# A change to a kernel

A Trainium2 kernel in Tile. Each change is traced through the code before it is run; then its result is given, and at the end why.

## The inputs

From the reference program:

~~~python
kernel_name = 'mk_gnn_resnorm_d1_gnn_r8_2c994b'
~~~

The reference program's inputs, by name, type and shape:

~~~text
x: float32 [6250, 64]
src: int32 [206250]
dst: int32 [206250]
edge_attr_64: float32 [206250, 64]
L0_gnn_u: float32 [1, 16]
L0_gnn_W1a: float32 [128, 128]
L0_gnn_b1a: float32 [128]
L0_gnn_W1b: float32 [64, 128]
L0_gnn_b1b: float32 [64]
L0_gnn_W2a: float32 [128, 128]
L0_gnn_b2a: float32 [128]
L0_gnn_W2b: float32 [64, 128]
L0_gnn_b2b: float32 [64]
L0_gnn_Wr: float32 [64, 128]
L0_gnn_br: float32 [64]
~~~

## The kernel

This version passes the check below. Parts that the changes do not touch are left out, as marked.

~~~python
import math
from contextlib import ExitStack
import concourse.bass as bass
import concourse.tile as tile
from concourse import mybir
from concourse._compat import with_exitstack
from concourse.masks import make_identity
F32 = mybir.dt.float32
F32R = mybir.dt.float32r
BF16 = mybir.dt.bfloat16
I32 = mybir.dt.int32
U16 = mybir.dt.uint16
# ... lines 13 to 19 left out
SUB = 4
# ... lines 21 to 41 left out
):
    nc = tc.nc
    N, D = x.shape
    H = w1aT.shape[1]
    E = src.shape[0]
    NT = E // P
    NB = N // P + 1
    assert E % P == 0 and N % P != 0 and 2 * D == P and H == P
    NS = -(-(NT + NB) // (RUNS * RED)) * RUNS * RED
    RUN = NS // RUNS
    NPAD = NS - NT
    W = D + 2
    const = ctx.enter_context(tc.tile_pool(name="const", bufs=1))
# ... lines 55 to 71 left out
    before = const.tile([P, P], F32, name="before")
    nc.vector.tensor_scalar(before, diff_i, 0.0, None, op0=ALU.is_gt)
# ... lines 74 to 86 left out
    def load(ap, name):
        t = const.tile(list(ap.shape), F32, name=name)
        nc.scalar.dma_start(t, ap)
        return t
    def column(ap, name):
        t = const.tile([ap.shape[0], 1], F32, name=name)
        nc.scalar.dma_start(t, ap.rearrange("(p o) -> p o", o=1))
        return t
    def row(ap, name):
        t = const.tile([P, ap.shape[0]], F32, name=name)
        nc.scalar.dma_start(t, bass.AP(tensor=ap.tensor, offset=ap.offset, ap=[[0, P], [1, ap.shape[0]]]))
# ... lines 98 to 137 left out
    with tc.tile_pool(name="sort", bufs=1) as sp, tc.tile_pool(name="sort_ps", bufs=1, space=PSUM) as spp:
# ... lines 139 to 160 left out
        tiles = sp.tile([P, NB], F32, name="tiles")
# ... lines 162 to 174 left out
        nc.vector.scalar_tensor_tensor(pads, tiles, float(P), total, op0=ALU.mult, op1=ALU.subtract)
# ... lines 176 to 190 left out
        for r in range(RUNS - 1):
            end = float((r + 1) * RUN - 1)
            nc.vector.tensor_scalar(cross[:, r, :], last, end, None, op0=ALU.is_gt)
            nc.vector.scalar_tensor_tensor(
                cross[:, r, :], starts, end, cross[:, r, :], op0=ALU.is_le, op1=ALU.mult
# ... lines 196 to 203 left out
    with (
        tc.tile_pool(name="slot", bufs=2) as slp,
        tc.tile_pool(name="slot1", bufs=1) as slp1,
# ... lines 207 to 217 left out
            slot = slp1.tile([P, n], F32, name="slot", padded_shape=[P, CH * GRP])
# ... lines 219 to 283 left out
    NF = N // P
# ... lines 285 to 302 left out
            oh = rp.tile([P, RUNS, RED, P], F32, name="oh")
# ... lines 304 to 312 left out
                for r in range(RUNS):
                    nc.tensor.matmul(ps[:, r, :], oh[:, r, j, :], rt[:, r, j, : D + 1], start=True, stop=True)
                if was is None:
                    nc.vector.tensor_copy(acc[:, :, j, :], ps)
                else:
                    for r in range(RUNS):
                        t = r * RUN + t0 + j
                        nc.vector.scalar_tensor_tensor(
                            acc[:, r, j, :], was[:, r, :], keep[:, t : t + 1], ps[:, r, :],
                            op0=ALU.mult, op1=ALU.add,
                        )
                was = acc[:, :, j, :]
            nc.scalar.dma_start(sums_v[:, :, t0 : t0 + RED, :], acc)
        nc.vector.tensor_copy(ends_at, was)
    with (
        tc.tile_pool(name="node1", bufs=1) as n1,
        tc.tile_pool(name="nw", bufs=3) as nw,
        tc.tile_pool(name="nw_ps", bufs=2, space=PSUM) as nps,
    ):
        for b in range(NB):
            nc.gpsimd.indirect_dma_start(
                out=agg[:, b, :],
                out_offset=None,
                in_=sums,
                in_offset=bass.IndirectOffsetOnAxis(ap=lastidx[:, b : b + 1], axis=0),
            )
        for r in range(RUNS - 1):
            part = n1.tile([P, NB, D + 1], F32, name="part")
            nc.vector.tensor_tensor(
                part,
                ends_at[:, r : r + 1, :].to_broadcast([P, NB, D + 1]),
                cross[:, r, :, None].to_broadcast([P, NB, D + 1]),
                op=ALU.mult,
            )
            nc.vector.tensor_add(agg, agg, part)
        xb = n1.tile([P, NB, D], F32, name="xb")
        nc.vector.tensor_add(xb, zin[:, :, :D], br_t[:, None, :].to_broadcast([P, NB, D]))
        rc = n1.tile([P, NB], F32, name="rc")
        y = n1.tile([P, NB, D], F32, name="y")
        mv = n1.tile([P, NB, 2], F32, name="mv")
        for b0 in range(0, NB, SUB):
            n = min(SUB, NB - b0)
            bs = slice(b0, b0 + n)
            nc.vector.tensor_scalar(rc[:, bs], agg[:, bs, D], 1.0, None, op0=ALU.max)
            nc.vector.reciprocal(rc[:, bs], rc[:, bs])
            nc.vector.tensor_tensor(
                zin[:, bs, D:], agg[:, bs, :D], rc[:, bs, None].to_broadcast([P, n, D]), op=ALU.mult
            )
            tr = nps.tile([P, SUB * P], F32, name="ntr")
            for j in range(n):
                nc.tensor.transpose(tr[:, j * P : (j + 1) * P], zin[:, b0 + j, :], ident)
            zT = nw.tile([P, SUB * P], F32, name="zT")
            nc.vector.tensor_copy(zT[:, : n * P], tr[:, : n * P])
            p1 = nps.tile([P, SUB * P], F32, name="np1")
            nc.tensor.matmul(p1[:, : n * P], w2a_t, zT[:, : n * P], start=True, stop=True)
            z1 = nw.tile([P, SUB * P], F32, name="z1")
            nc.scalar.activation(z1[:, : n * P], p1[:, : n * P], AF.Relu, bias=b2a_t)
            p2 = nps.tile([D, SUB * P], F32, name="np2")
            nc.tensor.matmul(p2[:, : n * P], w2b_t, z1[:, : n * P], start=True, stop=True)
            z2 = nw.tile([D, SUB * P], F32, name="z2")
            nc.scalar.activation(z2[:, : n * P], p2[:, : n * P], AF.Identity, bias=b2b_t)
            p3 = nps.tile([P, SUB, D], F32, name="np3")
            for j in range(n):
                js = slice(j * P, (j + 1) * P)
                nc.tensor.matmul(p3[:, j, :], z2[:, js], wrz_t, start=True, stop=False)
                nc.tensor.matmul(p3[:, j, :], zT[:D, js], wrx_t, start=False, stop=True)
            nc.vector.tensor_add(y[:, bs, :], p3[:, :n, :], xb[:, bs, :])
            st = nw.tile([P, SUB, 6], F32, name="st")
            for j in range(n):
                nc.vector.bn_stats(st[:, j, :], y[:, b0 + j, :])
                nc.vector.bn_aggr(mv[:, b0 + j, :], st[:, j, :])
        rstd = n1.tile([P, NB], F32, name="rstd")
        nc.scalar.activation(rstd, mv[:, :, 1], AF.Sqrt, bias=eps)
        nc.vector.reciprocal(rstd, rstd)
        for b in range(NB):
            nc.vector.tensor_scalar(
                y[:, b, :], y[:, b, :], mv[:, b, 0:1], rstd[:, b : b + 1], op0=ALU.subtract, op1=ALU.mult
            )
        nc.sync.dma_start(out[: NF * P].rearrange("(b p) f -> p b f", p=P), y[:, :NF, :])
        nc.sync.dma_start(out[NF * P :], y[:REM, NF, :])
# ... lines 393 to 399 stand in the diff
FULL = ((3, 6, 9, 12), (1,), ())
BIG = 2.0**20
LATE = 3
# ... lines 403 to 409 stand in the diff
SPREAD = 4.8
EARLY = 30
# ... lines 412 to 418 stand in the diff
OVERS = 6
PACED = range(PRE, 123)
SIDES, ENATS, CHUNK = 2, 2, 2
NODES = 8
BANK = 512
def order_of(ngr):
    return [i * STEP % ngr for i in range(ngr)]
@with_exitstack
def fast_path(
    ctx: ExitStack,
    tc: tile.TileContext,
    flag: bass.AP,
    xT: bass.AP,
    srcT: bass.AP,
    dst: bass.AP,
    first: bass.AP,
    edgeT: bass.AP,
    edgeJ: bass.AP,
    dstJ: bass.AP,
    w1b: bass.AP,
    w2b: bass.AP,
    w1aT: bass.AP,
    b1a: bass.AP,
    w1bT: bass.AP,
    b1b: bass.AP,
    w2aT: bass.AP,
    b2a: bass.AP,
    w2bT: bass.AP,
    b2b: bass.AP,
    wrT: bass.AP,
    br: bass.AP,
    out: bass.AP,
):
    nc = tc.nc
    D, N = xT.shape
    H = w1aT.shape[1]
    NT = srcT.shape[1]
    E = NT * P
    NB = N // P + 1
    NGR = NT // NG
    REM = N - (NB - 1) * P
    NE = len(EPOCHS)
    W = H + 2
    BLK = NG
    HALF = -(-NB // 2)
    COLS = BLK + JOINS
    T = COLS + 1
    MAIN, MID = WHOLE * SLOTS, (NB - WHOLE) * SLOTS
    FIXED = MAIN + MID
    SORTED = FIXED + SPARE
    PITCH = SORTED + SORTED % 2
    Q = MAIN
    JT = JOINS * JOIN
    assert JOIN * WHOLE == JOIN * SPARE == 2 * JOIN * MID == Q and Q + 2 == P
    WIDE = D + WIN
    AGAIN = (JOIN_FROM + OVER + EPOCHS[0]) // 2
    order = order_of(NGR)
    assert NT % NG == 0 and NGR == sum(EPOCHS) and HEAD % BLK == 0 and sorted(order) == list(range(NGR))
    class Epoch:
        pass
    class Step:
        def __init__(self, epoch, at, lo, hi, last=False):
            self.epoch, self.at, self.lo, self.hi, self.last = epoch, at, lo, hi, last
    def joined(k):
        if not JOIN_FROM <= k < JOIN_TO:
            return 0
        return JOINS - (k % MIX == 0)
    def direct(k):
        return BLK - JOIN * joined(k)
    def over(k):
        return joined(k - OVER) if k >= OVER else 0
    def counted(k):
        return direct(k) + over(k)
    def past_slots(nodes):
        mean = P * nodes * (1 / N - 1 / E)
        at, first, second = math.exp(-mean), 0.0, 0.0
        for i in range(8 * SLOTS):
            more = max(0, i - SLOTS)
            first, second = first + more * at, second + more * more * at
            at *= mean / (i + 1)
# ... lines 499 to 505 left out
        tiles = sum(direct(k) for k in blks)
# ... lines 507 to 519 left out
    epochs, at_blk = [], 0
    for e, n in enumerate(EPOCHS):
        ep_ = Epoch()
        ep_.first, ep_.end = at_blk, at_blk + n
        at_blk += n
        blks = range(ep_.first, ep_.end)
        taken = order[ep_.first : ep_.end]
# ... lines 527 to 532 left out
        ep_.most = [most_of(b) for b in range(NB)]
        ep_.cap = [-(-int(sum(m)) // P) for m in ep_.most]
        ep_.low = by_bin(low_of(0, n, ep_.first), low_of(NB - 1, n, ep_.first))
        ep_.steps, lo = [], by_bin(0, 0)
        for t in FULL[e]:
            at = next(k for k in range(n) if low_of(0, k, ep_.first) >= t)
            hi_ = by_bin(t, low_of(NB - 1, at, ep_.first))
            ep_.steps.append(Step(ep_, ep_.first + at, lo, hi_))
            lo = hi_
        assert all(a <= b for a, b in zip(lo, ep_.low))
        ep_.full = [*ep_.steps]
        if e == 0:
            mid = [(a + c) // 2 for a, c in zip(lo, ep_.cap)]
            ep_.steps.append(Step(ep_, ep_.end, lo, mid, True))
            lo = mid
        ep_.steps.append(Step(ep_, ep_.end, lo, ep_.cap, True))
        epochs.append(ep_)
    steps = [st for ep_ in epochs for st in ep_.steps]
    fixed = Epoch()
    fixed.name, fixed.first, fixed.end = "fixed", JOIN_FROM, JOIN_TO
    fixed.steps, lo = [], by_bin(0, 0)
    NSORT = JOIN * NJOIN
    GROUPS = -(-NSORT // P)
    for i in range(GROUPS):
        at = next(k for k in range(JOIN_TO + 1) if join_at[k] * JOIN >= min(P * (i + 1), NSORT))
        hi_ = by_bin((i + 1) * SLOTS, (i + 1) * SLOTS)
        fixed.steps.append(Step(fixed, at, lo, hi_))
        lo = hi_
    for ep_ in epochs:
        ep_.name, ep_.stride, ep_.top = "", max(ep_.cap) * P, ep_.cap
    PADT = 2
    const = ctx.enter_context(tc.tile_pool(name="fconst", bufs=1))
    dram = ctx.enter_context(tc.tile_pool(name="fdram", bufs=1, space=DRAM))
    for e, ep_ in enumerate(epochs):
        ep_.trash = P * sum(over(k) for k in range(ep_.first, ep_.end))
        ep_.empty = P * sum(over(k) for k in range(ep_.first, min(AGAIN, ep_.end)))
        assert max(ep_.empty, ep_.trash - ep_.empty) <= P * 255 or ep_.first > 0
        ep_.rows = dram.tile([ep_.trash + NB * ep_.stride, W], F32, name=f"rows{e}")
# ... lines 571 to 587 left out
    def load(ap, name):
        t = const.tile(list(ap.shape), F32, name=name)
        nc.sync.dma_start(t, ap)
        return t
    def column(ap, name):
        t = const.tile([ap.shape[0], 1], F32, name=name)
# ... lines 594 to 619 left out
    for e, ep_ in enumerate(epochs):
        ep_.tot = const.tile([P, 2 * HALF], F32, name=f"tot{e}")
# ... lines 622 to 629 left out
        of = tmp_i.rearrange("p (k t) -> p k t", t=BLK)
# ... lines 631 to 637 left out
    nc.vector.tensor_scalar(mvs[:, :, W + 1], mvs[:, :, H], float(epochs[0].trash), None, op0=ALU.mult)
    nc.vector.scalar_tensor_tensor(
        mvs[:, :, W + 1], mvs[:, :, W], float(epochs[0].stride), mvs[:, :, W + 1], op0=ALU.mult, op1=ALU.add
# ... lines 641 to 648 left out
        tc.tile_pool(name="oh", bufs=3) as ohp,
        tc.tile_pool(name="slotp", bufs=1, space=PSUM) as slpp,
        tc.tile_pool(name="hps", bufs=1, space=PSUM) as hpp,
    ):
        class Places:
            def __init__(self, n):
                self.free = [hpp.tile([P, BANK], F32, name=f"h_ps{i}") for i in range(n)]
            def tile(self, shape, dtype, name, hold=False):
# ... lines 657 to 659 left out
                if len(shape) == 2:
                    return place[:, : shape[1]]
                return place[:, : shape[1] * shape[2]].rearrange("p (a b) -> p a b", b=shape[2])
            def kept(self, shape):
                return self.free[0], self.tile(shape, F32, "h_ps", hold=True)
# ... lines 665 to 667 left out
        slp = by_slot.enter_context(tc.tile_pool(name="slot", bufs=2))
        slp1 = by_slot.enter_context(tc.tile_pool(name="slot1", bufs=1))
        slm = by_slot.enter_context(tc.tile_pool(name="joinp", bufs=4))
# ... lines 671 to 680 left out
        class Top:
# ... lines 682 to 684 left out
            def tile(self, shape, dtype, name):
                return self.pool.tile(shape, dtype, name=name)
# ... lines 687 to 723 left out
        def load_x(c):
            b0 = c * TILES
            n = min(TILES, NB - b0)
            have = min(N, (b0 + n) * P) - b0 * P
            x_of[c] = ohp.tile([P, TILES, P], F32, name="oh")
            x = x_of[c].rearrange("p b q -> p (b q)")
            if have < n * P:
                nc.vector.memset(x[:D, have : n * P], 0.0)
            nc.sync.dma_start(x_of[c][D : D + 1, :n, :], ones[:1, None, :].to_broadcast([1, n, P]))
            nc.sync.dma_start(x[:D, :have], xT[:, b0 * P : b0 * P + have])
# ... lines 734 to 741 left out
        def load_places():
            nc.sync.dma_start(dst_j, dstJ)
            nc.sync.dma_start(base_j, first.rearrange("(o g) -> o g", o=1).to_broadcast([P, NGR]))
        def joined_places():
            at_j = hp.tile([P, NGR], F32, name="h_ps")
            nc.vector.tensor_scalar(at_j, base_j, float(N - WIN), None, op0=ALU.min)
            nc.vector.tensor_tensor(
                rel_j, dst_j.rearrange("p (k t) -> p k t", t=JT), at_j[:, :, None].to_broadcast([P, NGR, JT]),
                op=ALU.subtract,
            )
# ... lines 752 to 759 left out
        def y_rows(c):
            b_hi = min(NB, (c + 1) * TILES)
            for b0 in range(c * TILES, b_hi, SUB):
                n = min(SUB, b_hi - b0)
                ps = hp.tile([P, SUB, H], F32, name="h_ps")
                for j in range(n):
                    b = b0 + j
                    nc.tensor.matmul(
                        ps[:, j, :], x_of[c][: D + 1, b - c * TILES, :], w1x_t, start=True, stop=True
# ... lines 769 to 784 left out
        on = words.bitcast(BF16)
# ... lines 786 to 798 left out
        less_ones = const.tile([P, P], BF16, name="less_ones")
        nc.vector.memset(less_ones, -1.0)
# ... lines 801 to 820 left out
            main = main.rearrange("p (r b) -> p r b", r=SLOTS)
            mid = mid.rearrange("p (b r) -> p r b", r=SLOTS)
            for of, b0, n in ((main, 0, WHOLE), (mid, WHOLE, NB - WHOLE)):
                for r in range(SLOTS):
                    nc.vector.tensor_scalar(
                        of[:, r], ramp[:, b0 + 1 : b0 + n + 1], 64.0, BIG + r, op0=ALU.mult, op1=ALU.add
                    )
            nc.vector.tensor_scalar(past_, ramp[:, :SPARE], 2.0, 2 * BIG, op0=ALU.mult, op1=ALU.add)
        def wrong(tot, tiles, sign, pool):
            for b0, b1 in ((0, NB - 1), (NB - 1, NB)):
                assert len(set(tiles[b0:b1])) == 1
                if tiles[b0] > 0:
                    over = pool.tile([P, NB], F32, name="over")
                    nc.vector.tensor_scalar(
                        over[:, b0:b1], tot[:, b0 + 1 : b1 + 1], float(tiles[b0] * P), None, op0=sign, op1=ALU.add,
                        accum_out=bad[:, state["bad"] :][:, :1],
                    )
                    state["bad"] += 1
        for ep_ in epochs:
            ep_.room = const.tile([P, NB], F32, name=f"room{ep_.name}{ep_.first}")
            runs = [b for b in range(NB) if b == 0 or ep_.cap[b] != ep_.cap[b - 1]]
            for b0, b1 in zip(runs, [*runs[1:], NB]):
                nc.gpsimd.memset(ep_.room[:, b0:b1], float(ep_.cap[b0] * P))
        def too_many(tot, ep_, pool):
            over = pool.tile([P, NB], F32, name="over")
            nc.vector.scalar_tensor_tensor(
                over, tot[:, 1 : NB + 1], ones[:, :1], ep_.room, op0=ALU.mult, op1=ALU.is_gt,
                accum_out=bad[:, state["bad"] :][:, :1],
            )
            state["bad"] += 1
        def tiles_of(lo, hi_):
            t0 = lo
            while t0 < hi_:
                n = -(-(hi_ - t0) // -(-(hi_ - t0) // RD))
                yield t0, n
                t0 += n
        hads = {}
        def bins_of(k):
            ep_ = epoch_of[k]
            j0, n = JOIN * joined(k), counted(k)
            oh = ohs.pop(k)
            if n != (counted(k - 1) if k else BLK):
                starts_at(n)
            t = n + 1
            had = slp.tile([P, 2 * HALF * t], BF16, name="had", padded_shape=[P, 2 * HALF * T])
            by_bin = oh.rearrange("p (b t) -> p b t", t=t)
            if j0:
                joh = johs[k] = slp.tile([P, j0, NQB], BF16, name="joh", padded_shape=[P, JT, NQB])
                nc.vector.tensor_tensor(
                    joh, ramp[:, None, :NQB].to_broadcast([P, j0, NQB]), hi[:, k, :j0, None].to_broadcast([P, j0, NQB]),
                    op=ALU.is_equal,
                )
            nc.vector.tensor_tensor(
                by_bin[:, :, 1:],
                ramp[:, :NQB, None].to_broadcast([P, 2 * HALF, n]),
                hi[:, k : k + 1, j0 : j0 + n].to_broadcast([P, 2 * HALF, n]),
                op=ALU.is_equal,
            )
            nc.vector.tensor_tensor_scan(had, on[:, : 2 * HALF * t], oh, 0.0, op0=ALU.mult, op1=ALU.add)
            oh, had = (v.rearrange("p (b t) -> p b t", t=t) for v in (oh, had))
            hads[k] = had
            return oh, had
        johs = {}
        ohs = {}
        def carried(k):
            t = counted(k) + 1
            oh = ohs[k] = slp.tile([P, 2 * HALF * t], BF16, name="bins", padded_shape=[P, 2 * HALF * T])
            by_bin = oh.rearrange("p (b t) -> p b t", t=t)
            if k == epoch_of[k].first:
                nc.vector.memset(by_bin[:, :, 0], 0.0)
            elif k < JOIN_FROM:
                nc.vector.tensor_tensor(
                    by_bin[:, :, 0], hads[k - 1][:, :, BLK], ramp[:, 1:2].to_broadcast([P, 2 * HALF]), op=ALU.mult
                )
            else:
                b0 = int(k == AGAIN)
                nc.scalar.copy(by_bin[:, b0:, 0], hads[k - 1][:, b0:, counted(k - 1)])
                if b0:
                    nc.vector.memset(by_bin[:, :1, 0], 0.0)
        def ranks(k):
# ... lines 901 to 914 stand in the diff
        def join_places(k):
            n = JOIN * joined(k)
            at = slm.tile([P, JT], F32, name="z_at")[:, :n]
            nc.vector.tensor_reduce(at, ranks(k), axis=mybir.AxisListType.X, op=ALU.max)
            more = slm.tile([P, JT], BF16, name="z_more")[:, :n]
            nc.vector.tensor_scalar(more, at, BIG + SLOTS - 0.5, 2.0, op0=ALU.is_gt, op1=ALU.mult)
            nc.vector.scalar_tensor_tensor(at, hi[:, k, :n], 64.0, at, op0=ALU.mult, op1=ALU.add)
            placed[k] = at, more
        def join_past(k):
            nc.tensor.matmul(past(k), before_w, placed[k][1], start=True, stop=True)
        def join_at_slots(k):
            nc.vector.tensor_tensor(z_ps[:, : JOIN * joined(k)], past(k), placed.pop(k)[0], op=ALU.max)
        placed = {}
        def slots(k):
            ep_ = epoch_of[k]
            at = (k - ep_.first) % SEG
            first_at = ep_.trash - 1 - BIG
            if at == 0:
                m = min(ep_.end - k, SEG)
                state["bin"] = slp1.tile([P, SEG, COLS], F32, name="bin_at")
                nc.vector.tensor_scalar(
                    state["bin"][:, :m, :BLK], hi[:, k : k + m, :BLK], float(ep_.stride), first_at, op0=ALU.mult, op1=ALU.add
                )
            if over(k) and ep_ is epochs[0]:
                nc.vector.tensor_scalar(
                    state["bin"][:, at, BLK:][:, : over(k)], overs[(k - OVER) % OVERS][:, : over(k), W + 1],
                    float(ep_.empty if k < AGAIN else ep_.trash), -1 - BIG, op0=ALU.max, op1=ALU.add
                )
            elif over(k):
                nc.vector.tensor_scalar(
                    state["bin"][:, at, BLK:][:, : over(k)], hi[:, k, BLK:][:, : over(k)], float(ep_.stride), first_at, op0=ALU.mult, op1=ALU.add
                )
            j0, n = JOIN * joined(k), counted(k)
            v = places(k)
            row = slp.tile([P, 2, T], F32, name="row")[:, : len(v), :n]
            for i, half in enumerate(v):
                nc.vector.tensor_reduce(
                    row[:, i], half[:, :, :n].rearrange("p b t -> p t b"), axis=mybir.AxisListType.X, op=ALU.max
                )
            if len(v) > 1:
                nc.vector.tensor_tensor(row[:, 0], row[:, 0], row[:, 1], op=ALU.max)
            def by_now(t):
                for i, half in enumerate(v):
                    nc.vector.tensor_scalar(
                        t.rearrange("p (i b) -> p i b", i=len(v))[:, i], half[:, :, n], -1.0, None, op0=ALU.mult
                    )
            nc.vector.scalar_tensor_tensor(
                rowidx[:, k % RING * COLS + j0 :][:, :n], row[:, 0], BIG - max(ep_.stride, ep_.trash) + 1,
                state["bin"][:, at, j0 : j0 + n], op0=ALU.max, op1=ALU.add,
            )
            if k + 1 == EARLY:
                early = slp1.tile([P, 2 * HALF], F32, name="full")
                by_now(early)
                wrong(early, epochs[0].low, ALU.is_gt, slp)
            for st in ep_.full:
                if k + 1 == st.at:
                    full = slp1.tile([P, 2 * HALF], F32, name="full")
                    by_now(full)
                    wrong(full, st.hi, ALU.is_lt, slp)
            if k + 1 == ep_.end:
                by_now(ep_.tot)
                if (ep_.end - ep_.first) * BLK > 255:
                    most = slp.tile([P, 2 * HALF], F32, name="most")
                    nc.vector.tensor_scalar(
                        most, hads[k][:, :, n], 255.5, None, op0=ALU.is_gt, op1=ALU.add,
                        accum_out=bad[:, state["bad"] :][:, :1],
                    )
                    state["bad"] += 1
        def marks(k, i):
            t = slice(i * JOIN, (i + 1) * JOIN)
            nc.vector.tensor_tensor(
                top.marks[(join_at[k] + i) % MARKS], codes[:, None, :].to_broadcast([P, JOIN, PITCH]),
                z_ps[:, t, None].to_broadcast([P, JOIN, PITCH]), op=ALU.is_equal,
            )
        def side(k, part_of):
            n = JOIN * joined(k)
            s, e = top.sides[k % SIDES], top.enats[k % ENATS]
            if part_of == 0:
                nc.scalar.copy(s[:, :n, :D], e[:, :n, :])
                nc.scalar.copy(s[:, :n, WIDE + 1 : WIDE + 3], lohi[:, :, k, :n].rearrange("p c t -> p t c"))
# ... lines 995 to 1107 left out
        def reached(k, share):
            names = [name for at, name in phases[k] if at <= share * phases[k][-1][0]]
# ... lines 1110 to 1125 left out
        def scatter(k):
            ep_ = epoch_of[k]
            e = epochs.index(ep_)
            j0 = JOIN * joined(k)
            def behind_clears(s, is_first):
                if k == EARLY and is_first:
# ... lines 1132 to 1140 left out
            def ones_(j):
# ... lines 1142 to 1166 left out
                for i, st in enumerate(ep_.full):
                    if st.at <= k:
                        tc.declare_no_dep(s.ins, group=f"reads{i}", reason="later edges have later slots")
                if k < EARLY:
                    tc.declare_no_dep(s.ins, group="cleared", reason="no edge has these slots yet")
                behind_clears(s, j == j0)
            for j in range(j0, j0 + counted(k)):
# ... lines 1174 to 1177 left out
        def clear_rest():
            for rows, n in zip(fixed.rows, (MAIN, MID)):
                if NSORT < GROUPS * P:
                    v = rows[NSORT * n :].rearrange("(t q) f -> q t f", q=n)
                    nc.scalar.dma_start(v, padrow[:n, None, :W].to_broadcast([n, v.shape[1], W]))
        def clear(e, i):
            ep_ = epochs[e]
# ... lines 1185 to 1200 left out
        def read(k, st, b0, nb, t0, n):
            rt = rts[state["rt"] % READS][:, : nb * n, :]
            state["rt"] += 1
            ep_ = st.epoch
# ... lines 1205 to 1219 left out
            if not st.last:
                for j in range(st.at, k + 1):
                    tc.declare_no_dep(s.ins, group=f"{ep_.name}block{j}", reason="later edges have later slots")
                tc.add_to_no_dep_group(f"{ep_.name}reads{ep_.full.index(st)}", s.ins)
            of = range(max(st.at - 1 - LEAD, ep_.first) * COLS, st.at * COLS)
# ... lines 1225 to 1233 left out
        def nodes_of(reads):
            res, at_tile = ohp.tile([P, TILES, P], F32, name="oh"), 0
# ... lines 1236 to 1245 left out
        def summed(reads, oh, of_bin, bins):
            tiles, at_tile = {b: [] for b in bins}, 0
            for st, b0, nb, t0, n, rt in reads:
# ... lines 1249 to 1253 left out
            for b, of in tiles.items():
                for i, (at, rows) in enumerate(of):
                    m = nc.tensor.matmul(
                        of_bin(b), oh[:, at, :], rows, start=i == 0, stop=i == len(of) - 1
# ... lines 1258 to 1260 left out
        def groups_of(stage):
            def size(b):
                return sum(st.hi[b] - st.lo[b] for st in stage)
            runs = []
            for b in range(NB):
                if size(b) == 0:
                    continue
                if not runs or len(runs[-1]) == SUMS or sum(map(size, runs[-1])) + size(b) > TILES:
# ... lines 1269 to 1271 left out
            for run in runs:
                reads = []
                for st in stage:
                    i = 0
                    while i < len(run):
                        lo, hi_ = st.lo[run[i]], st.hi[run[i]]
                        nb, c = 1, hi_ - lo
                        while (
                            i + nb < len(run) and (st.lo[run[i + nb]], st.hi[run[i + nb]]) == (lo, hi_)
                            and (nb + 1) * c <= RD and not (st.epoch is fixed and run[i] + nb == WHOLE)
                        ):
                            nb += 1
                        reads += [(st, run[i], nb, t0, n) for t0, n in tiles_of(lo, hi_)]
# ... lines 1285 to 1338 left out
        epoch_of = [ep_ for ep_ in epochs for _ in range(ep_.end - ep_.first)]
# ... lines 1340 to 1342 left out
        whole = sorted([*epochs[0].full, *fixed.steps], key=lambda st: st.at)
        summing = [tuple(whole[i : i + 2]) for i in range(0, len(whole), 2)]
        summing += [(st,) for st in steps[len(epochs[0].full) : -1]]
        open_at = [min(max(st.at for st in stage) + LATE, NGR) for stage in summing]
        opens = sorted({*open_at, NGR})
        for k in range(NGR + 1):
            for stage, at in zip(summing, open_at):
                if k == at:
# ... lines 1351 to 1365 left out
        for e in range(1, NE):
            clears.update({EARLY - 23 + 24 * e + 2 * i: (e, i) for i in range(CLEAR)})
        assert max(clears) < EPOCHS[0] and 5 + 2 * CLEAR <= EARLY
        def centred(w):
            n = w.shape[0]
# ... lines 1371 to 1384 left out
            n, cols = nodes_cols(b0)
            xin = top.xin
            ps = hp.tile([P, CHUNK * (P + D)], F32, name="h_ps")
            nc.tensor.matmul(ps[:, : n * P], w2x_t, xin[: D + 1, : n * P], start=True, stop=True)
            for j in range(n):
                nc.tensor.matmul(
                    ps[:, n * P + j * D : n * P + (j + 1) * D], xin[: D + 1, j * P : (j + 1) * P], wrx_t,
                    start=True, stop=True,
                )
            nc.vector.tensor_copy(top.nx[:, : n * (P + D)], ps[:, : n * (P + D)])
        def nodes_store(b0):
            n, cols = nodes_cols(b0)
            nc.sync.dma_start(nqs[:, cols], top.nx[:, : n * P])
            nc.sync.dma_start(
                xrs[:, b0 : b0 + n, :], top.nx[:, n * P : n * (P + D)].rearrange("p (b f) -> p b f", f=D)
            )
        nodes_at = {AHEAD_FROM + EVERY * i: b0 for i, b0 in enumerate(range(0, NB, CHUNK))}
        assert JOIN_FROM - 3 < AHEAD_FROM - 1 and max(nodes_at) < JOIN_TO
        in_order = ctx.enter_context(ExitStack())
        in_order.enter_context(
            tc.manual_schedule(
                engines={
                    mybir.EngineType.PE, mybir.EngineType.Activation, mybir.EngineType.DVE, mybir.EngineType.SP
                }
            )
        )
        bins_at = {NEAR - 2: (HEAD, NEXT), 27: (NEXT, 1040), 28: (1040, NT)}
        range_at = {29: (0, ALU.min), 30: (1, ALU.max)}
        assert NEXT % (SEG * BLK) == 0 and NEXT // BLK > max(bins_at) + 3
        for g in range(3):
            made[g] = group(g)
        window(0)
        carried(0)
        counts_of(0, *bins_of(0))
        columns(0)
        slots(0)
        for k, ep_ in enumerate(epoch_of):
            if k + 3 < NGR:
                made[k + 3] = group(k + 3)
            if k + 2 < NGR:
                join_edges(k + 2)
            due = len(issued) + len(marked) + len(to_issue)
            to_issue += groups_at[k]
            j0 = JOIN * joined(k)
            after = joined(k + 1) if k + 1 < NGR else 0
            if k + 2 < NGR and k > 0:
                carried(k + 2)
            if joined(k):
                marks(k, 0)
                collect(0)
            if k == 1:
                join_consts()
            if k == 0:
                low_bits(k)
                hidden(k, ((0, 4), (4, 3), (7, 3), (10, 3)))
                window(1)
                columns(1)
                carried(1)
                ahead = bins_of(1)
            if k + 1 < NGR:
                counts_of(k + 1, *ahead)
            if k == 0:
                carried(k + 2)
            *parts, last_part = {0: ((0, 4), (4, 3), (7, 3), (10, 3)), 2: ((6, 4), (10, 3)), 3: ((9, 4),)}[joined(k)]
            if k > 0:
                low_bits(k)
                hidden(k, parts)
            if k > 0 and joined(k - 1):
                join_rows(k - 1)
                made.pop(k - 1)
            if joined(k):
                g = sum_first(k) if due > 0 else None
            for i in range(1, joined(k)):
                marks(k, i)
            if after:
                side(k + 1, 0)
            if k + 2 < NEAR:
                window(k + 2)
            if k == JOIN_TO + 2:
                top = last_top()
# ... lines 1465 to 1474 stand in the diff
                    load_x(c)
# ... lines 1476 to 1481 stand in the diff
            if k == NEAR - 5:
                nc.sync.dma_start(src_i[:, HEAD:], srcT[:, HEAD:])
            if k in bins_at:
                bins(*bins_at[k])
            if k in range_at:
                i, o = range_at[k]
                nc.vector.tensor_reduce(out_of[:NGR, i : i + 1], rel, axis=mybir.AxisListType.X, op=o)
            if k == 1:
                wn1b, wn2b = load(w1b, "wn1b"), load(w2b, "wn2b")
                b1b_c, b2b_c = column(b1b, "b1b_c"), column(b2b, "b2b_c")
                w2x_t = const.tile([D + 1, H], F32, name="w2x_t")
                nc.sync.dma_start(w2x_t[:D, :], w2aT[:D])
                nc.sync.dma_start(w2x_t[D:, :], b2a.rearrange("(o p) -> o p", o=1))
                w2m_t = load(w2aT[D:], "w2m_t")
                wrz_t = load(wrT[:D], "wrz_t")
                wrx_t = const.tile([D + 1, D], F32, name="wrx_t")
                nc.sync.dma_start(wrx_t[:D, :], wrT[D:])
                nc.sync.dma_start(wrx_t[D:, :], br.rearrange("(o p) -> o p", o=1))
            if k == 4:
                wps = hp.tile([P, P], F32, name="h_ps")
                nc.tensor.matmul(wps, wn1b, w2m_t, start=True, stop=True)
                wam_t = const.tile([P, P], F32, name="wam_t")
                nc.vector.tensor_copy(wam_t, wps)
                wps = hp.tile([P, D], F32, name="h_ps")
                nc.tensor.matmul(wps, wn2b, wrz_t, start=True, stop=True)
                wzz_t = const.tile([P, D], F32, name="wzz_t")
                nc.vector.tensor_copy(wzz_t, wps)
                centred(wzz_t)
                wps = hp.tile([P, H + D], F32, name="h_ps")
                nc.tensor.matmul(wps[D : D + 1, :H], b1b_c, w2m_t, start=True, stop=True)
                nc.tensor.matmul(wps[D : D + 1, H:], b2b_c, wrz_t, start=True, stop=True)
                nc.vector.tensor_add(w2x_t[D:, :], w2x_t[D:, :], wps[D : D + 1, :H])
                nc.vector.tensor_add(wrx_t[D:, :], wrx_t[D:, :], wps[D : D + 1, H:])
                nc.vector.tensor_add(wrx_t[:D, :], wrx_t[:D, :], ident[:D, :D])
                centred(wrx_t)
            if k == 5:
                wps = hp.tile([P, D + 1], F32, name="h_ps")
                nc.tensor.transpose(wps, w2x_t, ident[: D + 1, : D + 1])
                w2x_r = top.nx[:, : D + 1]
                nc.vector.tensor_copy(w2x_r, wps)
                wps = hp.tile([P, D], F32, name="h_ps")
                nc.tensor.matmul(wps[: D + 1, :], w2x_r, wzz_t, start=True, stop=True)
                nc.vector.tensor_add(wrx_t, wrx_t, wps[: D + 1, :])
                nc.vector.tensor_scalar(w2x_t, w2x_t, -1.0, None, op0=ALU.mult)
            if k in nodes_at:
                nodes_ahead(nodes_at[k])
            if k - 1 in nodes_at:
                nodes_store(nodes_at[k - 1])
            if k + 1 in nodes_at:
                nodes_load(nodes_at[k + 1])
            if k == EARLY:
                clear_rest()
            if k in clears:
                clear(*clears[k])
            issue(k)
            if not joined(k):
                g = sum_first(k) if due > 0 else None
            if k + 1 < NGR:
                slots(k + 1)
            if after:
                join_places(k + 1)
                side(k + 1, 2)
            if k > 0:
                hidden(k, (last_part,))
            for t in range(0, JOIN * joined(k), 2):
                sort(k, t)
                if after and t == 2:
                    join_past(k + 1)
            if after and not joined(k):
                join_past(k + 1)
            if k + 2 < NGR:
                columns(k + 2, 1)
            if after:
                join_at_slots(k + 1)
            if g and joined(k):
                sum_rest(k, g)
                issue(k)
            if not joined(k):
                made.pop(k)
            if g and not joined(k):
                sum_rest(k, g)
                issue(k)
            if k > 0 and joined(k - 1):
                join_store(k - 1)
            if k >= LEAD:
                scatter(k - LEAD)
            for i in range(1, due):
                sum_next(k)
                issue(k)
            if due == 0:
                collect(0)
            if k == 1:
                y_rows(0)
# ... lines 1575 to 1581 stand in the diff
                places_in_windows()
        for k in range(NGR - LEAD, NGR):
            scatter(k)
        to_issue += groups_at[NGR]
        issue(NGR)
        while issued or marked:
            sum_next(NGR)
            issue(NGR)
        NF = N // P
        with tc.tile_pool(name="nw2", bufs=2) as nw2, tc.tile_pool(name="nw", bufs=3) as nw, tc.tile_pool(
            name="nw1", bufs=1
        ) as nw1, tc.tile_pool(name="nw5", bufs=5) as nw5:
            class Nodes:
                def __init__(self, g, i):
                    self.b0, self.nb = g.b0, g.nb
                    self.bins = slice(g.b0, g.b0 + g.nb)
                    self.nq, self.xr, self.i = top.x[i % NODES][:, : g.nb * P], top.xr[i % NODES], i
                def means(self):
                    rc = nw.tile([P, SUMS], F32, name="rc")[:, : self.nb]
                    nc.vector.tensor_scalar(rc, part[:, self.bins, H], 1.0, None, op0=ALU.max)
                    nc.vector.reciprocal(rc, rc)
                    self.rc = rc
                def scaled(self):
                    self.agg = nw2.tile([P, SUMS, H], F32, name="agg")
                    nc.gpsimd.tensor_tensor(
                        self.agg[:, : self.nb, :], part[:, self.bins, :H],
                        self.rc[:, :, None].to_broadcast([P, self.nb, H]), op=ALU.mult,
                    )
                def turned(self):
                    tr = hp.tile([P, SUMS * P], F32, name="h_ps")
                    for j in range(self.nb):
                        nc.tensor.transpose(tr[:, j * P : (j + 1) * P], self.agg[:, j, :], ident)
                    self.aT = nw2.tile([P, SUMS * P], F32, name="aT")[:, : self.nb * P]
                    nc.scalar.copy(self.aT, tr[:, : self.nb * P])
                def layer(self):
                    p1 = hp.tile([P, SUMS * P], F32, name="h_ps")[:, : self.nb * P]
                    nc.tensor.matmul(p1, wam_t, self.aT, start=True, stop=True)
                    nc.vector.tensor_max(self.nq, self.nq, p1)
                def residual(self):
                    p3 = hp.tile([P, SUMS, D], F32, name="h_ps")
                    for j in range(self.nb):
                        nc.tensor.matmul(p3[:, j, :], self.nq[:, j * P : (j + 1) * P], wzz_t, start=True, stop=True)
                    y = self.y = nw5.tile([P, SUMS, D], F32, name="y")
                    nc.vector.tensor_add(y[:, : self.nb, :], p3[:, : self.nb, :], self.xr[:, : self.nb, :])
                    load_nodes(self.i + NODES)
                def squares(self):
                    self.ssq = nw.tile([P, SUMS], F32, name="ssq")
                    if self.i + 5 >= len(last_groups) and (len(last_groups) - self.i) % 2 == 0:
                        sq = nw2.tile([P, SUMS, D], F32, name="sqs")[:, : self.nb, :]
                        y = self.y[:, : self.nb, :]
                        nc.vector.tensor_tensor(sq, y, y, op=ALU.mult)
                        nc.vector.tensor_reduce(
                            self.ssq[:, : self.nb], sq, axis=mybir.AxisListType.X, op=ALU.add
                        )
                        return
                    for j in range(self.nb):
                        sq = nw2.tile([P, D], F32, name="sq")
                        nc.scalar.activation(sq, self.y[:, j, :], AF.Square, accum_out=self.ssq[:, j : j + 1])
                def written(self):
                    n, b0 = self.nb, self.b0
                    rstd = nw.tile([P, SUMS], F32, name="rstd")
                    nc.scalar.activation(rstd[:, :n], self.ssq[:, :n], AF.Sqrt, bias=eps, scale=1.0 / D)
                    nc.vector.reciprocal(rstd[:, :n], rstd[:, :n])
                    y = self.y
                    by = nc.gpsimd if self.i + 2 < len(last_groups) else nc.vector
                    by.tensor_tensor(
                        y[:, :n, :], y[:, :n, :], rstd[:, :n, None].to_broadcast([P, n, D]), op=ALU.mult
                    )
                    full = min(n, NF - b0)
                    if full > 0:
                        nc.sync.dma_start(
                            out[b0 * P : (b0 + full) * P].rearrange("(b p) f -> p b f", p=P), y[:, :full, :]
                        )
                    if full < n:
                        nc.sync.dma_start(out[NF * P :], y[:REM, full, :])
            root = nw1.tile([P, 1], F32, name="root")
            nc.scalar.activation(root, eps, AF.Sqrt)
            to_issue += last_groups
            n_last, on_way = len(to_issue), []
            for i in range(n_last + 6):
# ... lines 1662 to 1676 left out
            for ep_ in epochs:
                wrong(ep_.tot, ep_.low, ALU.is_lt, nw1)
            for ep_ in epochs:
# ... lines 1680 to 1706 left out
def kernel(**inputs):
# ... lines 1708 to 1711 left out
    n, e = x.shape[0], src.shape[0]
# ... lines 1713 to 1716 left out
    of = (np.asarray(order_of(src.size // (P * NG)))[:, None] * (P * NG) + np.arange(P * NG)).reshape(-1)
    src_o, dst_o, edge_o = src[of], dst[of], edge[of]
    firsts = [a.reshape((-1, NG, P) + a.shape[1:])[:, : JOINS * JOIN] for a in (edge_o, dst_o)]
    arrays = {
# ... lines 1721 to 1729 left out
        "edgeJ": firsts[0].transpose(0, 2, 1, 3).reshape(-1, P, JOINS * JOIN * edge.shape[1]),
# ... lines 1731 to 1738 left out
    ap = {
        k: nc.dram_tensor(k, a.shape, mybir.dt.from_np(a.dtype), kind="ExternalInput").ap()
# ... lines 1741 to 1743 left out
    out = nc.dram_tensor("out_dram", x.shape, F32, kind="ExternalOutput").ap()
# ... lines 1745 to 1755 left out
~~~

## The check

Each version is built for the chip and then run in the instruction-level simulator with its race detector on. The run must end, and the outputs must be finite and agree with the reference within bounds. A version can fail by a data race, a semaphore race, a deadlock, NaN or inf, wrong values, a read of memory that it has not written, or a refusal by the build. The simulator fills memory that was never written with NaN and refuses most reads of bytes that still belong to an earlier tile. Tile gives a tile its slot at its first write; tiles of one tag take their slots in the order in which the code first writes them, while other ready work may be reordered; a deadlock over slots is found when the kernel is built. The race detector takes semaphore waits and drains, with what follows from them, as order. Queue order serves between TensorE's matmuls and transposes, except in the row-tile case below; on another engine it does not order a compute instruction's write after an earlier compute instruction's read, whatever the distance. It also counts as data races, when nothing orders them, two engines on one PSUM bank and 32-partition quadrant, reads included; two matmuls from different row tiles of one tiling mode into one bank and quadrant; and two Pool instructions in which different Q7 cores both read or both write the same 16 partitions, the cores being counted from each operand's start partition. A wait on an engine's compute instruction covers its earlier compute instructions. Most reads of SBUF or PSUM bytes last written under another tensor's name are refused, padding included.

## Change 1, to the kernel above

~~~diff
--- before.py
+++ after.py
@@ -393,7 +393,7 @@
 NG = 13
 WIN = 60
 STEP = 43
-EPOCHS = (110, 12, 2)
+EPOCHS = (114, 8, 2)
 NEAR = 8
 HEAD = 117
 NEXT = 468
@@ -403,7 +403,7 @@
 RD = 6
 SUMS, TILES = 3, 12
 SEG = 9
-PRE, AHEAD_FROM, EVERY = 9, 10, 2
+PRE, AHEAD_FROM, EVERY = 9, 8, 1
 RATES = {0: 55, 2: 20, 3: 20}
 RING = 7
 ROWS, EDGES, READS = 4, 4, 9
@@ -412,7 +412,7 @@
 CLEAR = 12
 LEAD = 2
 JOIN, JOINS, MIX, MARKS = 3, 3, 4, 3
-JOIN_FROM, JOIN_TO = 4, 110
+JOIN_FROM, JOIN_TO = 2, 110
 SLOTS, WHOLE = 3, 42
 SPARE = 42
 OVER = 4
@@ -901,14 +901,16 @@
             return cnts[1][:, : NQB * JOIN * joined(k)].rearrange("p (t b) -> p t b", b=NQB)
         def past(k):
             return cnts[1][:, NQB * JT :][:, : JOIN * joined(k)]
+        def asked(k):
+            return k + 1 in {EARLY, *(ep_.end for ep_ in epochs), *(st.at for ep_ in epochs for st in ep_.full)}
         def places(k):
-            t = counted(k) + 1
+            t = counted(k) + asked(k)
             n = 2 * HALF if joined(k) else HALF
             return [c[:, : n * t].rearrange("p (b t) -> p b t", t=t) for c in cnts[: 2 * HALF // n]]
         def counts_of(k, oh, had):
             for i, v in enumerate(places(k)):
                 b = slice(i * v.shape[1], (i + 1) * v.shape[1])
-                nc.tensor.matmul(v, less_ones, had[:, b, :], start=True, stop=False)
+                nc.tensor.matmul(v, less_ones, had[:, b, : v.shape[2]], start=True, stop=False)
                 nc.tensor.matmul(v[:, :, : counted(k)], less_before, oh[:, b, 1:], start=False, stop=True)
         def join_ranks(k):
             nc.tensor.matmul(ranks(k), before_w, johs[k], start=True, stop=True)
@@ -1465,10 +1467,10 @@
             if 0 <= k - JOIN_TO - 3 < NODES:
                 load_nodes(k - JOIN_TO - 3)
             if k == 0:
+                load_places()
                 for c in range(3):
                     load_x(c)
             if k == 1:
-                load_places()
                 load_dst()
             if k == 2:
                 for c in range(3, -(-NB // TILES)):
@@ -1476,6 +1478,8 @@
             if k + 2 < NGR:
                 columns(k + 2)
                 ahead = bins_of(k + 2)
+            if k == JOIN_FROM - 1:
+                joined_places()
             if after:
                 join_ranks(k + 1)
                 side(k + 1, 1)
@@ -1575,7 +1579,6 @@
             if k == 2:
                 y_rows(1)
                 y_rows(2)
-                joined_places()
             if k == 3:
                 for c in range(3, -(-NB // TILES)):
                     y_rows(c)
~~~

### Trace

1. Hunks, in order.
- `EPOCHS = (114, 8, 2)` moves four blocks from epoch 1 to epoch 0. It touches `ep_.trash`, `ep_.empty`, `AGAIN`, the row tables and the steps.
- `AHEAD_FROM, EVERY = 8, 1` retimes `nodes_at`, and with it `nodes_load`, `nodes_ahead`, `nodes_store`, `top.xin` and `top.nx`.
- `JOIN_FROM = 2` starts joined blocks two earlier. It touches `joined`, `over`, `counted`, `NSORT`, `marks` and `side`.
- `asked(k)` drops the totals column from the PSUM view in `places(k)`, and `counts_of` slices `had` to match.
- `load_places()` moves to k = 0.
- `joined_places()` moves from the end of k = 2 to the middle of k = JOIN_FROM - 1 = 1.

2. Epoch arithmetic. 114 + 8 + 2 = 124, the same sum as 110 + 12 + 2, so `NGR == sum(EPOCHS)` holds. `over(k)` is `joined(k - 4)`, nonzero for k = 6..113, so every carried-over tile now falls in epoch 0. The joined tiles total 108*3 - 27 = 297 over k = 2..109. `AGAIN` is (2 + 4 + 114)//2 = 60. The `empty` part sums `joined` over 2..55, which is 162 - 13 = 149, and the rest is 148. Both are below 255, so the assertion closes. `NSORT` is 891 against 873 before, and both give 7 groups of 128.

3. PSUM widths. The assertion `JOIN * WHOLE == JOIN * SPARE == 2 * JOIN * MID == Q` gives MID = 21, NB = 42 + 7 = 49 and HALF = 25. For k = 2, 3 and 5, `counted` is 13 - 9 = 4; for k = 4 it is 7; for k = 8 it is 7 + 2 = 9; in the middle, k = 61 gives 4 + 3 = 7. The widest joined view is 50*10 = 500 columns, when asked. For k = 110..113 the count is at most 16, so a half is 25*17 = 425. All fit in 512 fp32, the single bank that the Trainium skill (PSUM) allows one matmul output.

4. Does anything read column n when `asked(k)` is false? The readers are `by_now`, through `half[:, :, n]`. It is called for `k + 1 == EARLY`, for `k + 1 == st.at` with st in `ep_.full`, and for `k + 1 == ep_.end`. All three sets stand in `asked`. The row reduction reads only `half[:, :, :n]`. The check on `most` reads `hads[k][:, :, n]`, which is SBUF, and the scan still fills all n + 1 columns.

The first matmul takes `had[:, b, : v.shape[2]]`, so its shape is that of v in both cases. The second adds to columns 0..n-1, which the first wrote with start=True. The accumulation is intact.

5. Carries at the earlier join start. `carried(1)` takes `hads[0][:, :, BLK]`, with `counted(0)` = 13. `carried(2)` now goes to the `nc.scalar.copy` branch and reads column `counted(1)` = 13 of `hads[1]`, written by `bins_of(1)` earlier in k = 0. `carried(3)` reads column `counted(2)` = 4, written by `bins_of(2)` in k = 0. `carried(114)` is an epoch start and is zeroed. The indices agree. The body of `starts_at` is left out.

6. Is `rel_j` ready for the first joined block? `load_places()` issues both loads in k = 0. `joined_places()` in k = 1 reads `dst_j` and `base_j`, and Tile supplies the DMA waits. It stands before `join_ranks(2)` and `side(2, 1)`. `side(2, 0)` runs earlier in k = 1; its printed part reads `top.enats` and `lohi`, not `rel_j`, and its remainder is left out. `join_consts()` runs in k = 1, before `marks(2, 0)`. `join_edges(2)` now precedes `join_consts()`; its body is left out, so whether it needs anything from there cannot be told.

7. Does block 2 need y rows that are not yet stored? `y_rows(0)` comes at the end of k = 1. `if k + 2 < NEAR: window(k + 2)` calls `window(2)` in k = 0, as unjoined block 2 had before, so joining adds no printed read of stored y rows. The bodies of `window` and `group` are left out.

8. Node precomputation. `nodes_at` becomes {8 + i: 2i} for i = 0..24, keys 8..32. The assertions read -1 < 7 and 32 < 110, so both pass. The weights are finished at k = 5, before k = 8. Per iteration the printed order is `nodes_ahead(nodes_at[k])`, then `nodes_store(nodes_at[k - 1])`, then `nodes_load(nodes_at[k + 1])`.

Is `top.xin` safe? k = 7 loads chunk 0. k = 8 computes from it, then loads chunk 2. k = 9 computes chunk 2, then loads chunk 4. Each load follows the use of the previous contents, so this half closes.

9. Is `top.nx` safe? `nodes_ahead` ends with `nc.vector.tensor_copy(top.nx[:, : n * (P + D)], ps[...])`, and `nodes_store` sends `top.nx[:, : n * P]` to `nqs[:, cols]` and the remainder to `xrs`.
- The odd iteration separated them.
- Now k = 8 computes b0 = 0 into `top.nx`, and 7 is no key, so nothing is stored.
- k = 9 first computes b0 = 2 into `top.nx`, then calls `nodes_store(0)`, which stores the values of nodes 2*128 onward into the columns of b0 = 0.
- k = 20 computes b0 = 24, then stores it under b0 = 22.
- k = 32 computes b0 = 48 with n = 1, writing 192 columns, then stores under b0 = 46 with n = 2. That mixes new columns with those left from b0 = 46.
- k = 33 stores b0 = 48 correctly.

10. Could `top.nx` be a different buffer each time? No index by chunk appears, unlike `top.x[i % NODES]` or `top.sides[k % SIDES]`, and the k = 5 code slices the same name as one tile. Both functions take the plain attribute. The overwrite is also properly ordered: Tile makes the DVE copy at k = 9 the producer that the SP store waits for. There is no race and no unwritten read; the stale chunk is simply lost.

11. Does it reach the output? `Nodes` takes `self.nq` from `top.x` and `self.xr` from `top.xr`, which `load_nodes` fills. Its body is left out, but `nqs` and `xrs` are what `nodes_store` prepares for this stage. `layer` does `tensor_max(self.nq, self.nq, p1)`, and `residual` adds `self.xr`, which carries x itself. Nearly every node would get the x terms of a node 256 places further on. The values are finite and plainly different. The printed flags in `bad` count slots and bins, so no printed line lets this error select the general path.

12. Weighing. The epoch, count-column and join-start edits close where printed; a hidden dependence of `join_edges` on `join_consts` remains only possible. The collision on `top.nx` is certain on every schedule, because program order itself puts the overwrite before the store. The forecast is a run that ends with finite, wrong outputs.

Verdict before the run: it gives wrong values (chance of passing: 4 in 100).

### Result

The version deadlocked.

~~~text
DeadlockException: Deadlock detected!
Tile oh_510 (needed by I-511, InstMemset from kernel.py::731) is waiting for a slot of tag 'oh' (without tag= or offset=, a tile's tag is its name) of pool 'oh' (bufs=3); all of that tag's slots are held by oh_359, oh_362, oh_507.
If the tiles on a line above must be live at the same time, raise bufs= for their tag or give some of them another tag.
  line 1749, in kernel: with tile.TileContext(nc) as tc:
~~~

## Trying a fix

The memset belongs to the fifth `load_x`, chunk 4 (49 tiles in chunks of 12), at k = 2. Its `oh` slot is the one of chunk 1, likely `oh_359`, which `y_rows(1)` releases only at the end of k = 2. `JOIN_FROM = 2` makes `after` true there. In DVE order `join_places(3)` stands behind the memset; in PE order `join_past(3)` needs its result and stands before the matmuls of `y_rows(1)`. So memset, join places, join past and `y_rows(1)` wait in a circle. With `JOIN_FROM = 4`, `joined(3)` was 0 and that circle did not exist. A repair must put the last reads of chunk 1 before the memset in queue order. Moving `y_rows(1)` behind `y_rows(0)` does so without a fourth slot. Steps 9 to 12 already found the `top.nx` overwrite; storing before the next `nodes_ahead` mends it.

~~~diff
--- before.py
+++ after.py
@@ -1528,8 +1528,8 @@
                 nc.vector.tensor_add(wrx_t, wrx_t, wps[: D + 1, :])
                 nc.vector.tensor_scalar(w2x_t, w2x_t, -1.0, None, op0=ALU.mult)
+            if k - 1 in nodes_at:
+                nodes_store(nodes_at[k - 1])
             if k in nodes_at:
                 nodes_ahead(nodes_at[k])
-            if k - 1 in nodes_at:
-                nodes_store(nodes_at[k - 1])
             if k + 1 in nodes_at:
                 nodes_load(nodes_at[k + 1])
@@ -1577,6 +1577,6 @@
             if k == 1:
                 y_rows(0)
+                y_rows(1)
             if k == 2:
-                y_rows(1)
                 y_rows(2)
             if k == 3:
~~~

Chunks 0 and 1 are both consumed at the end of k = 1, so chunks 3 and 4 find two free slots at k = 2 and no wait points forward in code order. Each node chunk is now stored before `top.nx` is overwritten, and the DVE copy waits for that store. No space is added. The risk left is in unprinted bodies: `join_edges(2)` before `join_consts()`, or `top.xin` being loaded already at k = 7. Chance of passing: 72 in 100.

The patched version passed the check.

The run confirms that the circle is gone and that the outputs agree with the reference; it was not run on a chip. The patch cures both faults and keeps the whole change. It shortens the distance between the load of chunk 1 and its use by one iteration, and from k = 9 on each copy into `top.nx` now waits for the store that stands just before it in the same iteration. The word "must" in the try was too strict: a fourth slot, or `y_rows(1)` in front of `join_past(3)` in PE order, could also break the printed circle. Neither hunk was run alone, so the store order is supported by the code only. The risks named in unprinted bodies did not show.

## Why change 1 failed

Under `tc.manual_schedule` PE and DVE keep code order, so a first write that waits for a slot holds back everything behind it on its engine. The slot's last reader must therefore neither stand behind that write on the same engine nor depend, through data or through the order of another engine's queue, on anything behind it.

In the passing kernel the same loads stood at k = 2 in front of `y_rows(1)`. `joined(3)` was zero there, so the printed PE path to `y_rows(1)` held no `join_past`.

The second rule is for a buffer that one stage fills and a later one sends out. With one copy of `top.nx`, the store of a chunk must stand in the code before the next fill, because Tile orders accesses as the code writes them. `EVERY = 2` had left an iteration between two fills, in which the store ran and `top.nx` was not filled.

On a chip. The build stops while the instructions are being ordered, so no program exists and nothing reaches a chip.

The trace in hindsight. No step visited the unchanged loads `for c in range(3, -(-NB // TILES))` in k = 2 or counted the "oh" slots. Step 7 asked only about stored y rows and `window(2)`, and step 12 then said that the join-start edit closed "where printed". It was assumed that an earlier join adds no work that matters between a slot's request and its release. The printed `bufs=3`, the five chunks, the `manual_schedule` engines and `if after and t == 2: join_past(k + 1)` show otherwise.

Steps 8 to 11 found a second fault, and by the code that reasoning holds. The patched version stores first, but the wrong values themselves were never run. The forecast in step 12 and the verdict, a run that ends with finite, wrong outputs, were false, since the build stops before any program exists. The doubt about `join_edges(2)` in steps 6 and 12 came to nothing: the patched version keeps that order and passes. The counts in steps 2 and 3 recount correctly.

To carry over. When a change makes a stage start in an earlier iteration of a manually ordered loop, list for that iteration each engine's order, and check that no first write waiting for a slot stands ahead of the slot's last reader on the same engine, or ahead of work on which that reader depends, through data or through another engine's queue.
